# A change to a kernel

A Trainium2 kernel in raw Bass. Each change is traced through the code before it is run; then its result is given, and at the end why.

## The inputs

The reference program's inputs, by name, type and shape:

~~~text
x: float32 [4, 512, 512]
ctx_2048: float32 [4, 512, 512]
mask_BxS2_bk0: bool [4, 512]
L0_attn_q_w: float32 [512, 512]
L0_attn_q_b: float32 [512]
L0_attn_kv_w: float32 [1024, 512]
L0_attn_kv_b: float32 [1024]
L0_attn_o_w: float32 [512, 512]
L0_xattn_gamma: float32 []
L0_ffn_w_gate: float32 [2048, 512]
L0_ffn_w_up: float32 [2048, 512]
L0_ffn_w_down: float32 [512, 2048]
L1_attn_Wqkv: float32 [512, 1536]
L1_attn_bqkv: float32 [1536]
L1_attn_Wo: float32 [512, 512]
L1_attn_bo: float32 [512]
L1_ffn_gate_up_packed: int32 [2816, 64]
L1_ffn_gate_up_scales: float16 [4, 2816]
L1_ffn_down_packed: int32 [512, 176]
L1_ffn_down_scales: float16 [11, 512]
~~~

## The kernel

This version passes the check below. Parts that the changes do not touch are left out, as marked.

~~~python
from contextlib import ExitStack
import concourse.bass as bass
import numpy as np
from concourse import mybir
F32 = mybir.dt.float32
F32R = mybir.dt.float32r
BF16 = mybir.dt.bfloat16
F16 = mybir.dt.float16
I32 = mybir.dt.int32
U32 = mybir.dt.uint32
U8 = mybir.dt.uint8
U16 = mybir.dt.uint16
# ... lines 13 to 15 left out
P = 128
B, S, D = 4, 512, 512
# ... lines 18 to 21 left out
ROUND = 1.5 * 2.0 ** 23
PASSES = ((0, 0), (0, 1), (1, 0))
class Memory:
    def __init__(self, nc, tiles, names, stage):
        self.nc, self.tiles, self.names, self.stage, self.sems = nc, tiles, names, stage, []
    def sbuf(self, name, shape, dt=F32, side="left"):
        return self.tiles.enter_context(self.nc.sbuf_tensor(f"{self.stage}_{name}", shape, dt, side=side))
    def sem(self, name):
        self.sems.append(self.names.enter_context(self.nc.semaphore(f"{self.stage}_{name}")))
        return self.sems[-1]
# ... lines 32 to 38 left out
        for sem in self.sems:
            eng.sem_clear(sem)
class NormTiles:
    def __init__(self, nc, ctx, n):
# ... lines 43 to 45 left out
        self.rstd = ctx.enter_context(nc.sbuf_tensor(f"norm{n}_rstd", [P, NT], F32))
# ... lines 47 to 51 left out
def split_matmuls(pe, bank, lhs, rhs, tiles, before=None):
# ... lines 53 to 60 left out
    for sem, value in waits:
# ... lines 62 to 64 left out
def wait_tile(eng, sem, b, t, per=1, k=None):
# ... lines 66 to 75 left out
class Norm:
# ... lines 77 to 79 left out
        self.power_set, self.summed, self.measured, self.averaged, self.var_ready, self.rstd_ready, self.normed = (
            m.sem(n) for n in ("power_set", "summed", "measured", "averaged", "var_ready", "rstd_ready", "normed"))
# ... lines 82 to 91 left out
    def scale(self, dve, b, tiles=range(NT)):
# ... lines 93 to 99 left out
class TileNorm:
# ... lines 101 to 103 left out
        self.power_set, self.summed, self.measured, self.averaged, self.var_ready, self.rstd_ready, self.normed = (
            m.sem(n) for n in ("power_set", "summed", "measured", "averaged", "var_ready", "rstd_ready", "normed"))
# ... lines 106 to 126 left out
    def shift(self, pool, b, t):
        if not there(b, t):
            return
        i = t % NT
        wait_tile(pool, self.rstd_ready, b, t)
        pool.tensor_scalar(self.var[:, i:i + 1], self.mean_var[:, i, 0:1], self.rstd[:, i:i + 1], -1.0, ALU.mult,
                           ALU.mult).then_inc(self.shift_ready, 1)
    def scale_by_act(self, act, b, t):
# ... lines 135 to 138 left out
        act.activation(self.tile(b, t), self.tile(b, t), ACT.Identity, bias=self.var[:, i:i + 1],
                       scale=self.rstd[:, i:i + 1]).then_inc(self.normed, 1)
    def scale(self, dve, b, t):
# ... lines 142 to 149 left out
def rope_attention(nc, block, names, pairs, x_in, xT_in, qk_wT, v_w, o_wT, qk_bias, qk_bias_turned, v_bias, cos, sin, X, norm_tiles, banks, ident):
    NQ = 2 * NF
    with ExitStack() as ctx:
# ... lines 153 to 156 left out
        bias = m.sbuf("bias", [P, NQ])
# ... lines 158 to 169 left out
        neg = m.sbuf("neg", [P, NT])
        total = m.sbuf("total", [P, NT])
# ... lines 172 to 244 left out
        def _(pool):
            def add(b, o):
# ... lines 247 to 252 left out
                pool.tensor_tensor(qk[:, o % 2], rot[:, o % 2, 0], rot[:, o % 2, 1], ALU.add).then_inc(qk_summed, 1)
# ... lines 254 to 268 left out
        def _(act):
            act.dma_start(columns(w_raw[0], 0), columns(rows(qk_wT[0]), 0)).then_inc(q_loaded[0], 16)
            def x_highs(b, tiles=range(NF)):
                for f in tiles:
# ... lines 273 to 275 left out
                    act.activation(xT[:, 0, f], x_raw[b][:, f], ACT.Copy).then_inc(x_high, 1)
            def w_highs(o):
                w, c = divmod(o, NF)
                act.wait_ge((q_loaded, k_loaded)[w][c], 16)
                act.activation(columns(wT[:, 0, :, w], c), columns(w_raw[w], c), ACT.Copy).then_inc(w_high, 1)
            def qk_highs(b, o):
# ... lines 282 to 284 left out
                act.activation(qkT[:, 0, o], qk[:, o % 2], ACT.Copy).then_inc(qk_high, 1)
            def p_highs(b, t):
                act.wait_ge(p_turned, b * NT + t + 1)
                act.activation(pT[:, 0, t], banks[t][:], ACT.Copy).then_inc(p_high, 1)
# ... lines 289 to 293 left out
            for b in range(B):
# ... lines 295 to 298 left out
                if b == 0:
                    for e in range(NF):
                        act.wait_ge(fold_ready, e + 1)
                        act.activation(fold[:, 0, e], bank("fold", 0, e)[:], ACT.Copy).then_inc(fold_high, 1)
                    act.wait_ge(bias_ready, 1)
                    act.activation(fold_bias[:], bank("bias", 0, 0)[:], ACT.Copy).then_inc(bias_kept, 1)
                for t in range(NT):
                    act.wait_ge(v_biased, b * NT + t + 1)
                    act.activation(v[:, 0, t], v32[:, t % 2], ACT.Copy).then_inc(v_high, 1)
                if b + 1 < B:
                    x_highs(b + 1)
                for t in range(NT):
                    act.wait_ge(neg_ready, b * NT + t + 1)
                    act.activation(probs[:, t], bank("scores", b, t)[:], ACT.Exp, bias=neg[:, t:t + 1],
                                   accum_out=total[:, t:t + 1]).then_inc(probs_ready, 1)
# ... lines 314 to 321 left out
        def _(dve):
# ... lines 323 to 332 left out
            def rotate(b, o):
# ... lines 334 to 337 left out
                dve.scalar_tensor_tensor(out=r[:, 0], in0=source[:], scalar=bias[:, o:o + 1], in1=cosT[:, w],
                                         op0=ALU.add, op1=ALU.mult)
                for half in range(2):
                    to = slice(64 * half, 64 * half + 64)
                    at = slice(64 - 64 * half, 128 - 64 * half)
                    rotated = dve.scalar_tensor_tensor(out=r[to, 1], in0=source[at, :], scalar=bias_turned[to, o:o + 1],
                                                       in1=sinT[to, w], op0=ALU.add, op1=ALU.mult)
# ... lines 345 to 353 left out
            for b in range(B):
# ... lines 355 to 368 left out
                for t in range(NT):
# ... lines 370 to 372 left out
                    dve.tensor_tensor(v32[:, t % 2], bank("v", b, t)[:], fold_bias[:], ALU.add).then_inc(v_biased, 1)
                    dve.wait_ge(v_high, b * NT + t + 1)
                    dve.tensor_tensor(v[:, 1, t], v32[:, t % 2], v[:, 0, t].bitcast(F32), ALU.subtract).then_inc(v_low, 1)
                    if b:
                        norm.scale(dve, b - 1, (t,))
                for t in range(NT):
                    dve.wait_ge(scores_ready, b * NT + t + 1)
                    dve.tensor_reduce(neg[:, t:t + 1], bank("scores", b, t)[:], AX, ALU.max, negate=True).then_inc(neg_ready, 1)
# ... lines 381 to 391 left out
                dve.reciprocal(inverse[:], total[:]).then_inc(inverted, 1)
                dve.wait_ge(inverted, b + 1)
                dve.wait_ge(x_loaded[b], 16)
                for t in range(NT):
                    dve.wait_ge(out_ready, b * NT + t + 1)
                    dve.scalar_tensor_tensor(out=X[:, b, t, :], in0=bank("out", b, t)[:], scalar=inverse[:, t:t + 1],
                                             in1=X[:, b, t, :], op0=ALU.mult, op1=ALU.add).then_inc(norm.summed, 1)
        @block.tensor
        def _(pe):
# ... lines 401 to 438 left out
            to = take("bias", 0, 0)
# ... lines 440 to 467 left out
        return Past(norm, names, m.sems)
class TernaryWeights:
# ... lines 470 to 475 stand in the diff
        self.first = m.sbuf("first", [P, self.CHUNK], BF16, side="right")
        self.sums = m.sbuf("sums", [P, 3, 8], side="right")
        self.sums2 = m.sbuf("sums2", [P, 3], side="right")
        self.mean = m.sbuf("mean", [P, 3], side="right")
# ... lines 480 to 487 stand in the diff
        self.homes = [self.first[:]] + halves[:7]
    def load(self, sp, n, sources):
        w, c = divmod(n, 4)
        columns = rows(sources[w])[:, :, c * D:(c + 1) * D] if w < 2 else rows(sources[w])[:, 4 * c:4 * c + 4]
        sp.dma_start(self.chunks[n].rearrange("p (k n) -> p k n", k=4), columns).then_inc(self.loaded[n], 16)
    def sum(self, act, n, half, junk=None):
        w, c = divmod(n, 4)
        junk = self.first[:].bitcast(F32) if junk is None else junk
        act.wait_ge(self.loaded[n], 16)
        act.wait_ge(self.summed, 2 * n + half)
        act.activation(junk, self.chunks[n][:, half * 1024:half * 1024 + 1024], ACT.Abs,
                       accum_out=self.sums[:, w, 2 * c + half:2 * c + half + 1]).then_inc(self.summed, 1)
    def total(self, dve, of, n):
        dve.wait_ge(self.summed, 8 * of.stop)
        dve.tensor_reduce(self.sums2[:, of], self.sums[:, of], AX, ALU.add).then_inc(self.totals, 1)
    def means(self, dve, of, bank, n):
        dve.wait_ge(self.spread, n)
# ... lines 505 to 519 stand in the diff
    SCALE = 64 ** -0.5
    def __init__(self, nc, names, ctx_in, X):
        m = self.m = Memory(nc, None, names, "pairs")
# ... lines 523 to 533 left out
    def load(self, sp, g):
        b, pair = divmod(g, NT)
        for half in range(2):
            for h in range(2):
                to, at = slice(64 * half, 64 * half + 64), slice(64 * h, 64 * h + 64)
                sp.dma_start(self.xd[to, g % 2, h], self.X[at, b, pair, :]).then_inc(self.loaded[g % 2], 16)
                sp.dma_start(self.cd[to, g % 2, h],
                             self.ctx_in[b, pair * P + 64 * h:pair * P + 64 * h + 64]).then_inc(self.loaded[g % 2], 16)
# ... lines 542 to 559 left out
def head_attention(nc, block, names, past, pairs, start, ctxT_in, gamma_in, w_ternary, weights, X, norm_tiles, banks, ident):
    DH, NH = 64, 2
    TILES = NH * NF
    PAIRS = B * NT
# ... lines 564 to 576 stand in the diff
        xS, cH, cL = pairs.xS, pairs.cH, pairs.cL
        cT = m.sbuf("cT", [P, 2, NF, S])
        probs = m.sbuf("probs", [P, 4, D])
        pT = m.sbuf("pT", [P, 2, NH, NF, D])
        neg = m.sbuf("neg", [P, 2, TILES])
        total = m.sbuf("total", [P, 2, TILES])
        inverse = m.sbuf("inverse", [P, 2, TILES])
        spread = m.sbuf("spread", [P, 2, D])
# ... lines 585 to 590 stand in the diff
        scores_ready, neg_ready, probs_ready, p_turned, kept_by_act, kept_by_dve = (
            m.sem(n) for n in ("scores_ready", "neg_ready", "probs_ready", "p_turned", "kept_by_act", "kept_by_dve"))
        inverted, o_ready, spread_ready, spread_kept, scaled = (
            m.sem(n) for n in ("inverted", "o_ready", "spread_ready", "spread_kept", "scaled"))
        def kept(n):
            g, k = divmod(n, TILES)
            before = sum(j in BY_ACT for j in range(k))
# ... lines 598 to 605 left out
        def _(sp):
            past.over(sp)
            sp.dma_start(gamma[:], gamma_in.to_broadcast([P, 1])).then_inc(gamma_loaded, 16)
            for g in range(PAIRS):
                b, pair = divmod(g, NT)
                if g >= 2:
# ... lines 612 to 614 left out
                    pairs.load(sp, g)
# ... lines 616 to 620 left out
                    sp.dma_start(cT[:, b % 2], rows(ctxT_in[b])).then_inc(cT_loaded[b % 2], 16)
                if FIRST_LOAD <= g < FIRST_LOAD + 8:
# ... lines 623 to 630 stand in the diff
            past.over(pool)
            pool.memset(weights.ones[:], 1.0).then_inc(weights.ones_set, 1)
            pool.wait_ge(norm.power_set, 1)
            def add(g):
                b, pair = divmod(g, NT)
                pool.wait_ge(scaled, g + 1)
                pool.tensor_tensor(X[:, b, pair, :], part[:, g % 2], X[:, b, pair, :], ALU.add).then_inc(norm.summed, 1)
            for g in range(PAIRS + 1):
# ... lines 639 to 643 left out
                if g:
                    add(g - 1)
# ... lines 646 to 651 stand in the diff
            for n in range(ALL + TILES + 1):
                g, k = divmod(n, TILES)
                t = n - LAG
                if 0 <= t < ALL and t % TILES in BY_ACT:
# ... lines 656 to 659 left out
                    act.activation(to, source, ACT.Copy).then_inc(kept_by_act, 1)
                if n < ALL:
# ... lines 662 to 664 left out
                    act.activation(probs[:, n % 4], banks[n % 3][:], ACT.Exp, bias=neg[:, g % 2, k:k + 1],
                                   accum_out=total[:, g % 2, k:k + 1]).then_inc(probs_ready, 1)
                if k == 0 and g >= 2:
                    j = g - 2
                    act.wait_ge(spread_ready, j + 1)
                    if j >= 2:
                        act.wait_ge(scaled, j - 1)
# ... lines 672 to 681 stand in the diff
            norm.constants(dve)
            for n in range((PAIRS + 1) * TILES + 2):
                g, k = divmod(n, TILES)
                if (g, k) in PAST_STATISTICS_AT:
                    past.norm.statistics(dve, B - 1, PAST_STATISTICS_AT.index((g, k)))
# ... lines 687 to 690 left out
                if (g, k) in PAST_SCALE_AT:
                    past.norm.scale(dve, B - 1, (PAST_SCALE_AT.index((g, k)),))
                if n < ALL:
                    dve.wait_ge(scores_ready, n + 1)
                    dve.tensor_reduce(neg[:, g % 2, k:k + 1], banks[n % 3][:], AX, ALU.max, negate=True).then_inc(neg_ready, 1)
                t = n - LAG
                if 0 <= t < ALL and t % TILES not in BY_ACT:
# ... lines 698 to 702 left out
                if k == 2 and 1 <= g <= PAIRS:
# ... lines 704 to 707 left out
                    dve.reciprocal(inverse[:, j % 2], total[:, j % 2]).then_inc(inverted, 1)
                if k == 1 and 2 <= g <= PAIRS + 1:
# ... lines 710 to 712 left out
                    if j >= 2:
                        dve.wait_ge(norm.summed, j - 1)
                    dve.tensor_tensor(part[:, j % 2], banks[5 + j % 2][:], spread[:, j % 2], ALU.mult).then_inc(scaled, 1)
                if k == 3 and 2 <= g <= PAIRS:
                    norm.statistics(dve, 0, g - 2)
                if k == 4 and 4 <= g <= PAIRS:
                    norm.scale(dve, 0, g - 4)
                if (g, k) == (PAIRS, 5):
# ... lines 721 to 736 stand in the diff
                g, k = divmod(n, TILES)
                h, q = divmod(k, NF)
                if n < ALL:
# ... lines 740 to 747 left out
                if g == MEANS and k == 3:
                    pe.wait_ge(weights.ones_set, 1)
                    pe.wait_ge(weights.totals, 1)
                    pe.wait_ge(spread_kept, g - 1)
                    pe.matmul(banks[7][:, 0:2], weights.ones[:], weights.sums2[:, 0:2], start=True,
                              stop=True).then_inc(weights.spread, 1)
                t = n - LAG
                if 0 <= t < ALL:
                    pe.wait_ge(probs_ready, t + 1)
                    if t >= 2:
                        pe.wait_ge(*kept(t - 2))
# ... lines 759 to 762 left out
                if g >= 1 and k in (4, 6):
                    j, f0 = g - 1, k - 4
                    b, pair = divmod(j, NT)
                    if f0 == 0:
                        pe.wait_ge(cT_loaded[b % 2], 16 * (b // 2 + 1))
                        pe.wait_ge(*kept(j * TILES + 5))
                        pe.wait_ge(*kept(j * TILES + 7))
                        if j >= 2:
                            pe.wait_ge(scaled, j - 1)
                    for f in (f0, f0 + 1):
                        for hh in range(NH):
                            at = slice(DH * hh, DH * hh + DH)
                            last = pe.matmul(banks[5 + j % 2][at, :], cT[:, b % 2, f, pair * P + DH * hh:pair * P + DH * hh + DH],
                                             pT[:, j % 2, hh, f], start=f == 0, stop=f == NF - 1)
                    if f0 == 2:
# ... lines 778 to 782 left out
                        if g == MEANS:
                            pe.wait_ge(weights.measured, 1)
                        for qq in range(NF):
                            for hh in range(NH):
                                at = slice(DH * hh, DH * hh + DH)
# ... lines 788 to 792 left out
class TernaryStart:
# ... lines 794 to 796 left out
    def __init__(self, nc, names, weights, hadamard, X, banks, ident):
# ... lines 798 to 800 left out
        self.weights, self.hadamard, self.X, self.banks, self.ident = weights, hadamard, X, banks, ident
# ... lines 802 to 805 left out
        self.peak, self.step_x, self.rate = (self.place(n, [P, NT], F32, 32) for n in ("peak", "step_x", "rate"))
        self.steps = self.place("steps", [P, NT, 2], F32, 32)
        self.had_loaded, self.eye_ready = m.sem("had_loaded"), m.sem("eye_ready")
        self.peaked, self.stepped, self.rated, self.q_shifted, self.q_ready, self.q_turned, self.qT_ready = (
            m.sem(n) for n in ("peaked", "stepped", "rated", "q_shifted", "q_ready", "q_turned", "qT_ready"))
# ... lines 811 to 817 left out
    def quantized(self, dve, t):
        i = slice(t % NT, t % NT + 1)
# ... lines 820 to 826 left out
        dve.reciprocal(self.rate[:, i], self.step_x[:, i]).then_inc(self.rated, 1)
        dve.tensor_scalar(self.steps[:, t % NT], self.weights.mean[:, 0:2], self.step_x[:, i], None, ALU.mult)
        dve.wait_ge(self.rated, t + 1)
        dve.tensor_scalar(self.q32[:], x, self.rate[:, i], ROUND, ALU.mult, ALU.add).then_inc(self.q_shifted, 1)
# ... lines 831 to 833 left out
        dve.tensor_scalar(self.q[:, t % 2], self.q32[:], ROUND + self.QB - 1, ROUND, ALU.min,
# ... lines 835 to 842 left out
    def keep_q(self, act, t, bank=None):
        act.wait_ge(self.q_turned, t + 1)
        source = (self.banks[5][:] if bank is None else bank).bitcast(BF16)
        act.activation(self.qT[:, t % 2].rearrange("p f n -> p (f n)"), source[:, 0:D], ACT.Copy).then_inc(self.qT_ready, 1)
class CausalStart:
    DH, GH = 32, 4
    SCALE = DH ** -0.5
# ... lines 850 to 853 left out
    def __init__(self, nc, names, begin, top, gpsimd_copies, wqkv, qk_bias, X, banks, ident):
        m = self.m = Memory(nc, None, names, "causal_start")
        self.nc, self.begin, self.end, self.top, self.bottom = nc, begin, begin, top, top
        self.wqkv, self.qk_bias, self.X, self.banks, self.ident = wqkv, qk_bias, X, banks, ident
# ... lines 858 to 862 left out
        self.bias, self.extra = self.left("bias", [P, 2 * NF]), self.left("extra", [P, NT * GH])
        self.mask, self.lowest = self.left("mask", [P, P], I32), self.left("lowest", [P, 1])
        self.neg, self.total = self.left("neg", [P, 2, NT * GH]), self.left("total", [P, 2, NT * GH])
# ... lines 866 to 872 left out
        self.bias_loaded, self.warmed, self.masks, self.scaled_bias = (
            m.sem(n) for n in ("bias_loaded", "warmed", "masks", "scaled_bias"))
# ... lines 875 to 893 left out
    def load_bias(self, sp):
        sp.dma_start(self.bias[:], self.qk_bias).then_inc(self.bias_loaded, 16)
    def w_highs(self, act, n):
        w, c = self.PIECES[n]
        act.wait_ge(self.w_loaded[n], 16)
        act.activation(self.piece(self.wH, w, c), self.piece(self.raw, w, c), ACT.Copy,
                       scale=self.SCALE if w == 0 else 1.0).then_inc(self.w_high, 1)
# ... lines 901 to 910 left out
    def wait_split(self, pe, w, c):
        if w == 0:
            pe.wait_ge(self.q_low, c + 1)
        else:
            pe.wait_ge(self.kv_low, self.BY_GPSIMD.index((w, c)) + 1)
    def warm(self, act):
        act.wait_ge(self.bias_loaded, 16)
        act.activation(self.extra[:, 0:1], self.bias[:, 0:1], ACT.Exp).then_inc(self.warmed, 1)
    def scale_bias(self, dve):
        dve.wait_ge(self.warmed, 1)
        dve.tensor_scalar(self.bias[:, 0:NF], self.bias[:, 0:NF], self.SCALE, None, ALU.mult).then_inc(self.scaled_bias, 1)
    def turn_x(self, pe, f):
        transpose_tiles(pe, self.banks[f], self.X[:, 0][:, :, f * P:(f + 1) * P], self.ident).then_inc(self.x_turned, 1)
    def x_highs(self, act, f):
        act.wait_ge(self.x_turned, f + 1)
        act.activation(self.xT[:, 0, f], self.banks[f][:], ACT.Copy).then_inc(self.x_high, 1)
# ... lines 927 to 929 left out
    def project(self, pe, j):
        self.wait_split(pe, j, 0)
        pe.wait_ge(self.x_low, NF)
        w, at = (self.wH, self.wL), slice(j * D, j * D + P)
        split_matmuls(pe, self.banks[j][:], lambda a, k: w[a][:, k, at], lambda c, k: self.xT[:, c, k], NF).then_inc(self.qk_ready, 1)
    def column(self, G, j):
        return self.bias[:, j * NF + G % NF:j * NF + G % NF + 1]
    def high(self, act, G, j, bank):
# ... lines 938 to 943 left out
        act.activation(self.qk[:, j, 0], bank[:], ACT.Identity, bias=self.column(G, j)).then_inc(self.qk_high, 1)
    def low(self, dve, G, j, bank):
        dve.wait_ge(self.qk_high, 2 * G + j + 1)
        dve.scalar_tensor_tensor(out=self.qk[:, j, 1], in0=bank[:], scalar=self.column(G, j),
                                 in1=self.qk[:, j, 0].bitcast(F32), op0=ALU.add, op1=ALU.subtract).then_inc(self.qk_low, 1)
# ... lines 949 to 964 left out
def ternary_ffn(nc, block, names, past, start, then, w_ternary, weights, X, norm_tiles, banks, ident):
    FF = 4 * D
    NA = FF // P
    CH = FF // D
# ... lines 969 to 972 left out
    with ExitStack() as ctx:
# ... lines 974 to 991 left out
        down_home = [w_down[:, 4 * c:4 * c + 4].rearrange("p k n -> p (k n)") for c in range(CH)]
# ... lines 993 to 1000 left out
        def butterflies(eng, src, dst, h):
            s, d = halves(src, h), halves(dst, h)
            eng.tensor_tensor(d[:, :, 0], s[:, :, 0], s[:, :, 1], ALU.add)
# ... lines 1004 to 1025 left out
        def emptied(kind, t, i):
            return {"yT": (yT_ready, 2 * t + i + 1), "zT": (zT_ready, CH * t + i + 1), "y": (y_kept, CH * t + i + 1),
                    "qT": (qT_ready, t + 1)}[kind]
# ... lines 1029 to 1037 stand in the diff
                then.load_weights(sp, n)
            sp.wait_ge(z_ready, CH * TILES)
            then.load_bias(sp)
# ... lines 1041 to 1043 left out
        def _(pool):
            past.over(pool)
            for t in range(TILES):
# ... lines 1047 to 1055 left out
                norm.shift(pool, 0, t - 3)
# ... lines 1057 to 1061 left out
                then.stack(pool, 0, j, 1)
            for t in (LAST - 2, LAST - 1):
                norm.root(pool, 0, t)
# ... lines 1065 to 1076 stand in the diff
                act.activation(silu[:, c % 2], banks[c % 2][:], ACT.Silu, scale=steps[:, t % NT, 0:1]).then_inc(silu_ready, 1)
                if (t, c) in SUM_AT:
                    n, half = divmod(SUM_AT.index((t, c)), 2)
                    weights.sum(act, 8 + n, half, y[:, 0:1024])
            def keep_yT(t):
                if not tile(t):
                    return
                for g in range(2):
# ... lines 1085 to 1087 left out
                    act.activation(yT_of(t)[:, 8 * g:8 * g + 8].rearrange("p a n -> p (a n)"),
                                   bank("yT", t, g)[:].bitcast(BF16), ACT.Copy).then_inc(yT_ready, 1)
            def keep_zT(t):
                if not tile(t):
                    return
                for g in range(CH):
# ... lines 1094 to 1096 left out
                    act.activation(zT[:, 4 * g:4 * g + 4].rearrange("p a n -> p (a n)"), bank("zT", t, g)[:],
                                   ACT.Copy).then_inc(zT_ready, 1)
            def keep_y(t):
                if not tile(t):
                    return
                for c in range(CH):
# ... lines 1103 to 1105 left out
                    act.activation(y_of(t)[:, c * D:(c + 1) * D], bank("y", t, c)[:], ACT.Copy).then_inc(y_kept, 1)
            def shift_y(t):
                if not tile(t):
                    return
                act.wait_ge(y_rated, t + 1)
                act.activation(y_of(t), y_of(t), ACT.Copy, scale=rate_y[:, t % NT:t % NT + 1], bias=ROUND).then_inc(y_shifted, 1)
# ... lines 1112 to 1120 stand in the diff
                if tile(t + 1) and t >= 0:
                    n = t + 1
# ... lines 1123 to 1131 stand in the diff
                shift_y(t - 2)
            for t in range(-1, TILES):
                step(t)
# ... lines 1135 to 1151 left out
        def _(dve):
# ... lines 1153 to 1157 left out
            def round_weights(n):
                weights.shift(dve, n)
                weights.clip(dve, n)
# ... lines 1161 to 1182 left out
            def peaks(t):
                if not tile(t):
                    return
                i = slice(t % NT, t % NT + 1)
# ... lines 1187 to 1192 left out
                if t == 0:
                    dve.wait_ge(weights.measured, 2)
                dve.tensor_scalar(down_step[:, i], step_y[:, i], weights.mean[:, 2:3], NORMAL, ALU.mult, ALU.mult)
            def add_down(t):
# ... lines 1197 to 1200 left out
                dve.scalar_tensor_tensor(out=x, in0=banks[4][:], scalar=down_step[:, t % NT:t % NT + 1], in1=x,
                                         op0=ALU.mult, op1=ALU.add).then_inc(norm.summed, 1)
            def round_y(t):
# ... lines 1204 to 1207 left out
                    dve.wait_ge(y_turned, 2 * t)
                dve.tensor_scalar(yq[:], y_of(t), ROUND + QB - 1, ROUND, ALU.min, ALU.subtract).then_inc(yq_ready, 1)
# ... lines 1210 to 1239 stand in the diff
                    then.x_lows(dve, 0)
                    then.x_lows(dve, 1)
                    round_y(t - 2)
# ... lines 1243 to 1270 left out
        def _(pe):
# ... lines 1272 to 1277 left out
            def gate_up(t, c):
                if not tile(t):
                    return
                n = CH * t + c
                if c == 0:
                    pe.wait_ge(qT_ready, t + 1)
                for to, w, ready, freed in ((banks[c % 2], gate, gate_ready, silu_ready), (banks[2 + c % 2], up, up_ready, z_ready)):
                    if n >= 2:
                        pe.wait_ge(freed, n - 1)
                    if t == 0:
                        pe.wait_ge(weights.kept, (CH if w is up else 0) + c + 1)
                    for k in range(NF):
                        last = pe.matmul(to[:], qT[:, t % 2, k], w[c][:, k], start=k == 0, stop=k == NF - 1)
                    last.then_inc(ready, 1)
            def turn_y(t):
                if not tile(t):
                    return
                pe.wait_ge(yq_ready, t + 1)
                for g in range(2):
                    to = take("yT", t, g).bitcast(BF16)
                    for a in range(8):
                        last = pe.transpose(to[:, a * P:(a + 1) * P], yq[:, (8 * g + a) * P:(8 * g + a + 1) * P], eye16[:])
                    last.then_inc(y_turned, 1)
            def turn_z(t):
                if not tile(t):
                    return
                pe.wait_ge(butterfly, 3 * (t + 1))
                for g in range(CH):
                    to = take("zT", t, g)
                    for k in range(4):
                        last = pe.transpose(to[:, k * P:(k + 1) * P], z2[:, t % 2, (4 * g + k) * P:(4 * g + k + 1) * P], ident)
                    last.then_inc(z_turned, 1)
# ... lines 1310 to 1318 left out
            def down(t):
                if not tile(t):
# ... lines 1321 to 1344 stand in the diff
                    start.turn_q(pe, t + 1, take("qT", t + 1, 0))
                if t == LAST:
# ... lines 1347 to 1355 left out
            turn_y(LAST - 2)
            turn_z(LAST - 1)
            down(LAST - 2)
            products(LAST - 1)
            turn_z(LAST)
            then.project(pe, 0)
            products(LAST)
            turn_y(LAST - 1)
            then.project(pe, 1)
            down(LAST - 1)
            turn_y(LAST)
            down(LAST)
        return Past(norm, names, m.sems)
def causal_attention(nc, block, names, past, first, start, v_bias, wo, bo_row, later, own_head, X, norm_tiles, banks, ident):
# ... lines 1370 to 1389 left out
    with ExitStack() as ctx:
# ... lines 1391 to 1393 left out
        mask, lowest, neg, total, weight = first.mask, first.lowest, first.neg, first.total, first.weight
# ... lines 1395 to 1403 left out
        spread = m.sbuf("spread", [P, S])
# ... lines 1405 to 1407 left out
        bo = spread[:]
# ... lines 1409 to 1424 left out
        later_tiles = slice(0, LATER)
# ... lines 1426 to 1433 left out
        def exps_done(n):
            G, k = divmod(n, STEPS)
            return G * NT * GH + sum(HEADS[:k + 1])
        def unit_kept(n):
            G, u = divmod(n, NU)
            first = sum(one in BY_ACT for one in range(u))
# ... lines 1440 to 1442 left out
        def tile(n):
# ... lines 1444 to 1447 left out
            return view, i, h, heads, slice(i * GH + h, i * GH + h + heads)
# ... lines 1449 to 1454 left out
        def _(sp):
# ... lines 1456 to 1468 left out
            start.load(sp)
        @block.gpsimd
        def _(pool):
# ... lines 1472 to 1482 left out
            for G in range(1, GROUPS + 1):
# ... lines 1484 to 1486 left out
                if G % NF in (2, 0):
# ... lines 1488 to 1493 left out
                    for t in (0, 1) if G % NF else (2, 3):
                        pool.tensor_tensor(X[:, past_b, t, :], X[:, past_b, t, :], o_bias[:], ALU.add).then_inc(biased, 1)
# ... lines 1496 to 1499 left out
        def _(act):
            past.over(act)
            def x_highs(b, f, bank):
                act.wait_ge(x_turned, b * NF + f + 1)
                act.activation(xT[:, 0, f], banks[bank][:], ACT.Copy).then_inc(x_high, 1)
            def keep(G, u):
                act.wait_ge(p_turned, G * NU + u + 1)
                act.wait_ge(values_done, G)
                i, j = UNITS[u]
                act.activation(pT[:, ROW[j] + i - j].rearrange("p h t -> p (h t)"), banks[3 + (G * NU + u) % 2][:],
                               ACT.Copy).then_inc(kept_by_act, 1)
            def keep_v(b, t):
                act.wait_ge(v_ready, b * NT + t + 1)
                act.wait_ge(values_done, b * NF)
                act.activation(v[:, t], banks[6 + t % 2][:], ACT.Copy).then_inc(v_kept, 1)
            def exps(n):
# ... lines 1516 to 1522 left out
                for one in range(heads):
                    at = columns.start + one
                    act.activation(probs_of(i)[:, h + one], view[:, one], ACT.Exp, bias=neg[:, G % 2, at:at + 1],
                                   accum_out=total[:, G % 2, at:at + 1]).then_inc(probs_ready, 1)
            def own_weights(G):
                act.wait_ge(*((counted, G) if G else (counts, NT + 1)))
                act.activation(own_columns, by_tile(neg[:, G % 2, later_tiles]), ACT.Exp,
                               bias=lowest[:, 0:1]).then_inc(weights_ready, 1)
            def keep_spread(G):
# ... lines 1532 to 1534 left out
                act.activation(spread[:], banks[7][:], ACT.Copy).then_inc(spread_kept, 1)
            for n in range(GROUPS * STEPS + 10):
                G, k = divmod(n, STEPS)
                b, g = divmod(G, NF)
                for u in BY_ACT:
                    if (k - TURN[u] - 1) % STEPS == 0 and 0 <= (n - TURN[u] - 1) // STEPS < GROUPS:
                        keep((n - TURN[u] - 1) // STEPS, u)
# ... lines 1542 to 1558 left out
        def _(dve):
# ... lines 1560 to 1564 left out
            def keep(G, u):
                dve.wait_ge(p_turned, G * NU + u + 1)
                dve.wait_ge(values_done, G)
                i, j = UNITS[u]
                dve.tensor_copy(pT[:, ROW[j] + i - j].rearrange("p h t -> p (h t)"),
                                banks[3 + (G * NU + u) % 2][:]).then_inc(kept_by_dve, 1)
            def tops(n):
# ... lines 1572 to 1581 left out
                if i == NT - 1:
                    dve.tensor_reduce(neg[:, G % 2, columns], view, AX, ALU.max, negate=True).then_inc(neg_ready, 1)
                else:
                    dve.tensor_reduce(neg[:, G % 2, columns], view, AX, ALU.max, negate=True).then_inc(tops_ready, 1)
# ... lines 1586 to 1588 left out
            def invert(G):
# ... lines 1590 to 1597 left out
                dve.tensor_tensor(old[:, later_tiles], old[:, later_tiles], extra[:, later_tiles],
                                  ALU.add).then_inc(wholed, 1)
# ... lines 1600 to 1846 left out
class Fp4Weights:
# ... lines 1848 to 1857 left out
        self.shift = m.sbuf("shift", [P, 1], I32)
# ... lines 1859 to 1864 left out
    def load(self, sp, i, gu_packed):
        words = gu_packed.rearrange("(g j) i c -> j g i c", g=self.NG)
        if i >= self.ROOM:
            sp.wait_ge(self.packed, i - self.ROOM + 1)
        for nibble in range(4):
            sp.dma_start(self.raw[32 * nibble:32 * nibble + 32, :, i % self.ROOM],
                         words[:, :, i]).then_inc(self.loaded[i % self.ROOM], 16)
# ... lines 1872 to 1898 left out
class MemoryStart:
    def __init__(self, nc, names, ctx_in, ctxT_in, mask_in, X, banks, ident):
        m = self.m = Memory(nc, None, names, "start")
        self.ctx_in, self.ctxT_in, self.mask_in, self.X, self.banks, self.ident = ctx_in, ctxT_in, mask_in, X, banks, ident
# ... lines 1903 to 1925 left out
    def load(self, sp):
        for k in range(NF):
            self.key_piece(sp, 0, k)
        self.load_mask(sp, 0)
        for k in range(NT):
            self.value_piece(sp, 0, k)
# ... lines 1932 to 1943 left out
def memory_attention(nc, block, names, past, start, weights, then, fp4_in, X, norm_tiles, banks, ident):
    SCALE = D ** -0.5
# ... lines 1946 to 1952 left out
    with ExitStack() as stack:
# ... lines 1954 to 1964 left out
        neg = m.sbuf("neg", [P, NT])
        total = m.sbuf("total", [P, NT])
# ... lines 1967 to 2104 left out
        def _(dve):
# ... lines 2106 to 2136 left out
            def add(s):
# ... lines 2138 to 2230 left out
class Fp4Start:
# ... lines 2232 to 2235 left out
        self.weights, self.d_packed, self.d_scales, self.banks, self.ident = weights, d_packed, d_scales, banks, ident
# ... lines 2237 to 2248 left out
    def load(self, sp):
        sp.dma_start(self.d_raw[:], self.d_packed).then_inc(self.d_loaded, 16)
        sp.dma_start(self.d_scale[:], self.d_scales.to_broadcast([4, 32, 5, D])).then_inc(self.ds_loaded, 16)
# ... lines 2252 to 2262 left out
def fp4_ffn(nc, block, names, past, start, weights, out, X, norm_tiles, banks, ident):
# ... lines 2264 to 2269 left out
    with ExitStack() as stack:
# ... lines 2271 to 2297 left out
        def scale(n, g, half):
# ... lines 2299 to 2403 left out
        def _(dve):
# ... lines 2405 to 2453 left out
            def add(k):
# ... lines 2455 to 2511 left out
        def _(pe):
# ... lines 2513 to 2528 left out
            def gate_up(n, half):
                b, i = divmod(n, NI)
                for g in range(NG):
                    if half:
                        pe.wait_ge(*((gate_odd, 2 * n + g // 2 + 1) if g % 2 else (gate_even, 2 * n + g // 2 + 1)))
                    elif i:
                        up_emptied(n - 1, g)
                    else:
                        pe.wait_ge(x_high, NG * b + g + 1)
                        pe.wait_ge(x_low, NG * b + g + 1)
                        if n == 0 and g == 2:
                            past.over(pe)
                    sums(n, g, half, (gate_ready, up_ready)[half])
# ... lines 2542 to 2581 left out
def decoder_kernel(nc, ins, out):
    with ExitStack() as ctx:
# ... lines 2584 to 2586 left out
        banks = [ctx.enter_context(nc.psum_tensor(f"bank{n}", [P, 512], F32)) for n in range(8)]
# ... lines 2588 to 2590 left out
        with nc.Block() as block:
# ... lines 2592 to 2608 left out
            with ExitStack() as shared:
# ... lines 2610 to 2612 left out
                w_ternary = (i["w_gate"], i["w_up"], i["w_down"])
# ... lines 2614 to 2703 left out
~~~

## The check

Each version is built for the chip and then run in the instruction-level simulator with its race detector on. The run must end, and the outputs must be finite and agree with the reference within bounds. A version can fail by a data race, a semaphore race, a deadlock, NaN or inf, wrong values, a read of memory that it has not written, or a refusal by the build. The simulator fills memory that was never written with NaN and refuses most reads of bytes that still belong to an earlier tile.

## Change 1, to the kernel above

~~~diff
--- before.py
+++ after.py
@@ -470,6 +470,8 @@
     FF = 4 * D
     CHUNK = FF
     EPS = 1e-5
+    SHIFT_BY_ACT = (0, 1, 2, 10, 11)
+    CLIP_BY_POOL = (3, 4, 5, 6, 7)
     def __init__(self, nc, ctx, names):
         m = self.m = Memory(nc, ctx, names, "weights")
         self.raw = [m.sbuf(f"raw{w}", [P, 4, self.CHUNK], side="right") for w in range(2)]
@@ -480,8 +482,10 @@
         self.rate = m.sbuf("rate", [P, 3], side="right")
         self.ones = m.sbuf("ones", [P, P], side="right")
         self.loaded = [m.sem(f"loaded_{n}") for n in range(12)]
-        self.ones_set, self.summed, self.totals, self.spread, self.measured, self.rated, self.shifted, self.clipped, self.kept = (
-            m.sem(n) for n in ("ones_set", "summed", "totals", "spread", "measured", "rated", "shifted", "clipped", "kept"))
+        self.ones_set, self.summed, self.totals, self.spread, self.measured, self.rated, self.kept = (
+            m.sem(n) for n in ("ones_set", "summed", "totals", "spread", "measured", "rated", "kept"))
+        self.shifted_by_act, self.shifted_by_dve, self.clipped_by_pool, self.clipped_by_dve = (
+            m.sem(n) for n in ("shifted_by_act", "shifted_by_dve", "clipped_by_pool", "clipped_by_dve"))
         raw = [self.raw[n // 4][:, n % 4] for n in range(8)]
         self.chunks = raw + [raw[n] for n in (2, 3, 6, 7)]
         halves = [raw[n].bitcast(BF16)[:, h * self.CHUNK:(h + 1) * self.CHUNK] for n in (0, 1, 4, 5) for h in range(2)]
@@ -505,15 +509,30 @@
         dve.tensor_scalar(self.mean[:, of], bank, 1.0 / float(self.FF * D), self.EPS, ALU.mult, ALU.max).then_inc(self.measured, 1)
         dve.wait_ge(self.measured, n)
         dve.reciprocal(self.rate[:, of], self.mean[:, of]).then_inc(self.rated, 1)
+    def shifted(self, n):
+        if n in self.SHIFT_BY_ACT:
+            return self.shifted_by_act, self.SHIFT_BY_ACT.index(n) + 1
+        return self.shifted_by_dve, n + 1 - sum(k < n for k in self.SHIFT_BY_ACT)
+    def clipped(self, n):
+        if n in self.CLIP_BY_POOL:
+            return self.clipped_by_pool, self.CLIP_BY_POOL.index(n) + 1
+        return self.clipped_by_dve, n + 1 - sum(k < n for k in self.CLIP_BY_POOL)
     def shift(self, dve, n):
         dve.wait_ge(self.rated, n // 8 + 1)
         dve.tensor_scalar(self.chunks[n], self.chunks[n], self.rate[:, n // 4:n // 4 + 1], ROUND, ALU.mult,
-                          ALU.add).then_inc(self.shifted, 1)
+                          ALU.add).then_inc(self.shifted_by_dve, 1)
+    def shift_by_act(self, act, n):
+        act.wait_ge(self.rated, n // 8 + 1)
+        act.activation(self.chunks[n], self.chunks[n], ACT.Copy, scale=self.rate[:, n // 4:n // 4 + 1],
+                       bias=ROUND).then_inc(self.shifted_by_act, 1)
     def clip(self, dve, n):
-        dve.wait_ge(self.shifted, n + 1)
-        dve.tensor_scalar(self.chunks[n], self.chunks[n], ROUND + 1, ROUND - 1, ALU.min, ALU.max).then_inc(self.clipped, 1)
+        dve.wait_ge(*self.shifted(n))
+        dve.tensor_scalar(self.chunks[n], self.chunks[n], ROUND + 1, ROUND - 1, ALU.min, ALU.max).then_inc(self.clipped_by_dve, 1)
+    def clip_by_pool(self, pool, n):
+        pool.wait_ge(*self.shifted(n))
+        pool.tensor_scalar(self.chunks[n], self.chunks[n], ROUND + 1, ROUND - 1, ALU.min, ALU.max).then_inc(self.clipped_by_pool, 1)
     def keep(self, act, n, home=None):
-        act.wait_ge(self.clipped, n + 1)
+        act.wait_ge(*self.clipped(n))
         act.wait_ge(self.kept, n)
         act.activation(self.homes[n] if home is None else home, self.chunks[n], ACT.Copy, bias=-ROUND).then_inc(self.kept, 1)
 class HeadPairs:
@@ -564,13 +583,15 @@
     ALL = PAIRS * TILES
     LAG = 3
     BY_ACT = (1, 3, 4, 6, 7)
-    FIRST_LOAD, FIRST_SUM, MEANS = 1, 3, 13
+    FIRST_LOAD, FIRST_SUM, MEANS = 1, 3, 11
     PAST_STATISTICS_AT = ((0, 3), (0, 5), (0, 7), (1, 0))
     PAST_SCALE_AT = ((3, 0), (3, 2), (3, 5), (3, 7))
     CLEAR_AT = PAIRS - NT + 1
-    SHIFT_AT = ((14, 2), (14, 7), (15, 6), (16, 2))
-    CLIP_AT = ((14, 6), (15, 2), (15, 7), (16, 6))
-    KEEP_AT = ((15, 5), (16, 1), (16, 3), (16, 6))
+    SHIFT_BY_ACT_AT = {(11, 7): 0, (12, 3): 1, (12, 7): 2}
+    CLIP_AT = {(12, 6): 0, (13, 2): 1, (13, 6): 2}
+    SHIFT_AT = {(14, 2): 3, (14, 6): 4, (15, 2): 5, (15, 6): 6, (16, 2): 7}
+    CLIP_BY_POOL_AT = {13: (3, 4), 14: (5, 6), 15: (7,)}
+    KEEP_AT = {(13, 3): 0, (13, 7): 1, (14, 5): 2, (15, 1): 3, (15, 5): 4, (16, 1): 5, (16, 3): 6, (16, 6): 7}
     with ExitStack() as ctx:
         m = Memory(nc, ctx, names, "heads")
         pairs.room(m)
@@ -585,6 +606,7 @@
         part = m.sbuf("part", [P, 2, D])
         gamma = m.sbuf("gamma", [P, 1])
         gamma_eye = m.sbuf("gamma_eye", [P, P])
+        warmed = m.sbuf("warmed", [P, 1])
         norm = TileNorm(m, X, norm_tiles)
         gamma_loaded, gamma_ready = m.sem("gamma_loaded"), m.sem("gamma_ready")
         cT_loaded = [m.sem(f"cT_loaded_{slot}") for slot in range(2)]
@@ -623,8 +645,8 @@
                     weights.load(sp, g - FIRST_LOAD, w_ternary)
             sp.wait_ge(pairs.stacked, PAIRS)
             start.load_hadamard(sp)
-            for n in (8, 9):
-                sp.wait_ge(weights.kept, n - 5)
+            for n, kept_first in ((8, 3), (9, 4), (10, 7)):
+                sp.wait_ge(weights.kept, kept_first)
                 weights.load(sp, n, w_ternary)
         @block.gpsimd
         def _(pool):
@@ -646,6 +668,8 @@
                 if g + 2 < PAIRS:
                     pairs.lows(pool, g + 2)
                 norm.root(pool, 0, g - 2)
+                for n in CLIP_BY_POOL_AT.get(g, ()):
+                    weights.clip_by_pool(pool, n)
         @block.scalar
         def _(act):
             past.over(act)
@@ -672,10 +696,13 @@
                     act.activation(spread[:, j % 2], banks[7][:], ACT.Copy).then_inc(spread_kept, 1)
                 if k in (3, 5) and FIRST_SUM <= g < FIRST_SUM + 8:
                     weights.sum(act, g - FIRST_SUM, (3, 5).index(k))
+                if (g, k) in SHIFT_BY_ACT_AT:
+                    weights.shift_by_act(act, SHIFT_BY_ACT_AT[g, k])
                 if (g, k) in KEEP_AT:
-                    weights.keep(act, KEEP_AT.index((g, k)))
+                    weights.keep(act, KEEP_AT[g, k])
+                if n == ALL:
+                    act.activation(warmed[:], neg[:, 0, 0:1], ACT.Silu)
             start.keep_q(act, 0)
-            weights.keep(act, 4)
         @block.vector
         def _(dve):
             past.over(dve)
@@ -721,16 +748,14 @@
                     norm.scale(dve, 0, PAIRS - 3)
                 if (g, k) == (PAIRS, 7):
                     start.quantized(dve, 0)
-                    weights.shift(dve, 4)
-                    weights.clip(dve, 4)
                 if g == MEANS - 1 and k == 6:
                     weights.total(dve, slice(0, 2), 1)
                 if g == MEANS and k == 5:
                     weights.means(dve, slice(0, 2), banks[7][:, 0:2], 1)
                 if (g, k) in SHIFT_AT:
-                    weights.shift(dve, SHIFT_AT.index((g, k)))
+                    weights.shift(dve, SHIFT_AT[g, k])
                 if (g, k) in CLIP_AT:
-                    weights.clip(dve, CLIP_AT.index((g, k)))
+                    weights.clip(dve, CLIP_AT[g, k])
         @block.tensor
         def _(pe):
             for n in range(ALL + TILES):
@@ -1029,9 +1054,8 @@
         @block.sync
         def _(sp):
             past.over(sp)
-            for n in (10, 11):
-                sp.wait_ge(weights.kept, n - 3)
-                weights.load(sp, n, w_ternary)
+            sp.wait_ge(weights.kept, 8)
+            weights.load(sp, 11, w_ternary)
             sp.wait_ge(weights.kept, 12)
             sp.wait_ge(up_ready, CH * TILES)
             for n in range(4):
@@ -1065,12 +1089,10 @@
         @block.scalar
         def _(act):
             past.over(act)
-            SUM_AT = ((0, 2), (0, 3), (1, 0), (1, 1), (1, 2), (1, 3), (2, 0), (2, 1))
+            SUM_AT = ((0, 0), (0, 1), (0, 2), (0, 3), (1, 0), (1, 1), (1, 2), (1, 3))
             def silus(t, c):
                 if not tile(t):
                     return
-                if t == 0 and c:
-                    weights.keep(act, 4 + c)
                 act.wait_ge(gate_ready, CH * t + c + 1)
                 if CH * t + c >= 2:
                     act.wait_ge(z_ready, CH * t + c - 1)
@@ -1112,9 +1134,15 @@
             def step(t):
                 silus(t, 0)
                 silus(t, 1)
+                if t == 3:
+                    weights.shift_by_act(act, 11)
                 keep_yT(t - 3)
                 keep_zT(t - 2)
                 silus(t, 2)
+                if t == 2:
+                    weights.shift_by_act(act, 10)
+                if t == 3:
+                    weights.keep(act, 9, down_home[1])
                 norm.scale_by_act(act, 0, t - 4)
                 keep_y(t - 2)
                 silus(t, 3)
@@ -1123,9 +1151,8 @@
                     if n >= 2:
                         act.wait_ge(up_ready, CH * (n - 1))
                     start.keep_q(act, n, bank("qT", n, 0)[:])
-                if t in (2, 3):
-                    for n in (2 * t + 4, 2 * t + 5):
-                        weights.keep(act, n, down_home[n - 8])
+                for n in {2: (8,), 3: (10, 11)}.get(t, ()):
+                    weights.keep(act, n, down_home[n - 8])
                 if t == LAST:
                     for f in range(NF):
                         then.x_highs(act, f)
@@ -1210,30 +1237,31 @@
             def step(t):
                 z_chunk(t, 0)
                 if t == 0:
-                    round_weights(7)
                     quantized(1)
+                if t == 2:
+                    weights.total(dve, slice(2, 3), 2)
+                if t == 3:
+                    weights.clip(dve, 10)
                 butterfly_stage(t - 1, 0)
                 z_chunk(t, 1)
+                if t == 2:
+                    weights.means(dve, slice(2, 3), banks[4][:, 0:1], 2)
+                    round_weights(8)
                 butterfly_stage(t - 1, 1)
-                if t == 2:
-                    weights.total(dve, slice(2, 3), 2)
                 z_chunk(t, 2)
                 if t > 0:
                     quantized(t + 1)
+                if t == 2:
+                    round_weights(9)
+                if t == 3:
+                    weights.clip(dve, 11)
                 butterfly_stage(t - 1, 2)
                 if t == -1:
-                    for n in (5, 6):
-                        round_weights(n)
                     past.norm.statistics(dve, 0, TILES - 1)
                 if t in (0, 1):
                     past.norm.scale(dve, 0, TILES - 2 + t)
                 if t == 2:
                     dve.wait_ge(past.norm.normed, TILES)
-                if t == 2:
-                    weights.means(dve, slice(2, 3), banks[4][:, 0:1], 2)
-                if t in (2, 3):
-                    for n in (2 * t + 4, 2 * t + 5):
-                        round_weights(n)
                 z_chunk(t, 3)
                 peaks(t - 2)
                 if t == LAST:
@@ -1321,24 +1349,25 @@
                     return
                 if t == 0:
                     pe.wait_ge(weights.measured, 2)
-                    pe.wait_ge(weights.kept, 12)
                 else:
                     pe.wait_ge(norm.summed, t)
                 for g in range(2):
                     pe.wait_ge(yT_ready, 2 * t + g + 1)
                     for a in range(8 * g, 8 * g + 8):
+                        if t == 0 and a % 4 == 0:
+                            pe.wait_ge(weights.kept, 9 + a // 4)
                         last = pe.matmul(banks[4][:], yT_of(t)[:, a], w_down[:, a], start=a == 0, stop=a == NA - 1)
                 last.then_inc(down_ready, 1)
             def step(t):
                 gate_up(t, 0)
                 gate_up(t, 1)
-                turn_y(t - 3)
-                turn_z(t - 2)
-                gate_up(t, 2)
                 if t == 2:
                     pe.wait_ge(weights.totals, 2)
                     pe.matmul(banks[4][:, 0:1], weights.ones[:], weights.sums2[:, 2:3], start=True,
                               stop=True).then_inc(weights.spread, 1)
+                turn_y(t - 3)
+                turn_z(t - 2)
+                gate_up(t, 2)
                 products(t - 2)
                 gate_up(t, 3)
                 if tile(t + 1) and t >= 0:
~~~

### Trace

1. Hunks in order.
 - Weights constants: `SHIFT_BY_ACT`, `CLIP_BY_POOL`.
 - Weights semaphores: `shifted` and `clipped` are split by engine, two names net more.
 - Weights methods: index helpers, `shift_by_act`, `clip_by_pool`; `keep` waits `clipped(n)`.
 - Head constants: `MEANS` 13 to 11, new schedules for chunks 0–7.
 - Head `warmed` [P,1] in SBUF.
 - Head SP: load of chunk 10 joins 8 and 9.
 - Head Pool: clips at g 13–15.
 - Head ACT: shifts 0–2, keeps 0–7, a `Silu` at n == `ALL`; the tail `keep(act, 4)` is gone.
 - Head DVE: shift and clip of 4 after `quantized` gone; lookups by dict.
 - FFN SP: only chunk 11 loads here.
 - FFN ACT: `SUM_AT` two chunks earlier, keeps 5–7 gone, shifts 10 and 11, keep 9 moved.
 - FFN DVE: rounds 5–7 gone; total, means, rounds 8 and 9, clips 10 and 11 moved.
 - FFN PE: per-chunk `kept` waits in `down`; bank 4 column-sum matmul before `turn_y`.

2. Semaphore counts. `shifted(0..2)` gives by_act 1, 2, 3. `shifted(3)` is 3+1−3 = 1 by DVE, 7 gives 5, 8 gives 6, 9 gives 7; 10 and 11 give by_act 4 and 5. DVE issues shifts 3,4,5,6,7,8,9 and ACT 0,1,2,10,11, so each count names its chunk. `clipped(0..2)` is by_dve 1–3, 3–7 by_pool 1–5, 8 is 8+1−5 = 4, and 11 is 7. DVE clips 0,1,2,8,9,10,11; Pool 3..7. Every one of the four semaphores has one incrementing engine, so different increments cannot meet one wait.

3. Means at g = 11. Are the sums done? `FIRST_SUM` 3 puts the last sum (n=7, half 1) on ACT at (10,5). DVE `total` at (10,6) waits `summed` 16, and ACT (10,5) needs only earlier `neg_ready`. PE at (11,3) waits `totals` 1 and `spread_kept` 10; ACT at (11,0) has j = 9 and raises it to 10. DVE at (11,5) waits `spread` 1 and reads bank 7; PE at (11,6) waits `measured` 1 before writing bank 7 again. Bank 7 is ordered on both sides.

4. Operands. `act.activation(..., ACT.Copy, scale=self.rate[...], bias=ROUND)` has a [P,1] scale and an immediate bias, the form of `shift_y`. The Trainium skill's ScalarE page says scale and bias are one fused multiply-add applied before the function, so one rounding replaces two; only near-ties of the ternary rounding could move. `pool.tensor_scalar` min/max works on fp32 in SBUF; Pool touches no PSUM. `warmed` reads `neg[:, 0, 0:1]`, last written by DVE at g = 14, k = 0, and ACT's `Exp` there used it; DVE writes `neg` only for n < `ALL`. The bytes are written and stay still.

5. Chunks 0–7 on ACT and DVE. ACT shifts 0 at (11,7) after `rated` 1 from DVE (11,5); DVE clips it at (12,6); ACT keeps it at (13,3). Chunk 1: (12,3), (13,2), (13,7). Chunk 2: (12,7), (13,6), (14,5). Each wait points to an earlier iteration. `keep(0)` writes `first`, once the sums' junk: clipped ← shifted ← `rated` ← `totals` ← `summed` 16 orders it.

6. Can Pool's clips stall the loop? At g=13 Pool does `add(12)` (needs `scaled` 13, DVE (14,1)), `lows(15)`, `root(11)`, then clip 3 (DVE (14,2)) and clip 4 (DVE (14,6)). DVE (14,3) statistics of tile 12 need `add(12)`, which precedes the clips. Iteration 14: `add(13)` needs DVE (15,1), clips 5 and 6 need (15,2) and (15,6). DVE (15,3) needs `add(13)`, before those clips; (15,4) scales tile 11, rooted at 13. Iteration 15: `add(14)` at DVE (16,1), `root(13)`, clip 7 after DVE (16,2). DVE (16,3) needs `add(14)`, (16,5) needs `root(13)`, both ahead of clip 7. `lows` ends at g = 13, before any clip. The DVE wait `norm.summed, j - 1` at (17,1) asks 14, from iteration 14. ACT keeps 3..7 at (15,1), (15,5), (16,1), (16,3), (16,6) wait for clips gated by DVE (14,2), (14,6), (15,2), (15,6), (16,2). No circle appears. Lines 639–643 are left out and stay undecided.

7. Aliased homes. Homes 1..7 are raw0 h0, raw0 h1, raw1 h0, raw1 h1, raw4 h0, raw4 h1, raw5 h0. `keep(3)` overwrites raw1 after `keep(1)` read it; `keep(5)` writes raw4 after `keep(4)`; `keep(7)` writes raw5 after `keep(5)`; `act.wait_ge(self.kept, n)` orders each. Loads: chunk 8 into raw2 at `kept` 3, 9 into raw3 at 4, 10 into raw6 at 7, 11 into raw7 at 8. Each equals the index of the chunk that last used the bytes, plus one. `gate_up` at t = 0 wants `kept` up to 8, now all supplied by the head stage, so the removed keeps 5–7 leave no unmet wait.

8. FFN sums. `SUM_AT` maps (0,0),(0,1) to chunk 8, up to (1,2),(1,3) for 11, each waiting its own `loaded`. SP issues load 11 after `kept` 8, without needing ACT's sums. Junk is `y[:, 0:1024]`; its next writer, `keep_y(0)`, is in step 2 after `products(0)`, which PE issues after waiting `totals` 2, hence after `summed` 24. The first junk write moves from (0,2) to (0,0); what `past.over(act)` covers is in left-out lines, though the `silu` write just before it stands under the same guard.

9. Step 2 across engines. PE does `gate_up(2,0)`, `gate_up(2,1)` (needs `z_ready` 8, the end of step 1), then waits `totals` 2. DVE gives it after `z_chunk(2,0)`, which wants ACT `silus(2,0)` and that PE output; `summed` 24 is finished at ACT (1,3). Might ACT block it? ACT's `keep_zT(0)` waits for PE `turn_z(0)`, after the matmul, but `silus(2,0)` and `silus(2,1)` come before. DVE `z_chunk(2,1)` then `means` gets `spread` 2, and `rated` becomes 2. `round_weights(8)` follows, its clip waiting by_dve 6. PE `gate_up(2,2)` asks `z_ready` 9, already given. ACT `silus(2,2)` then shifts 10 with `rated` 2 present; `silus(2,3)` asks `z_ready` 10, `z_chunk(2,1)`. `keep(8)` follows clip 8 (by_dve 4).

10. Step 3. DVE after `z_chunk(3,0)` clips 10 on by_act 4 from step 2. ACT shifts 11 after `silus(3,1)`; DVE clips 11 after `z_chunk(3,2)`, which needs ACT `silus(3,2)`. Between lie `keep_yT(0)` and `keep_zT(1)`: `round_y(0)` needs `shift_y(0)` at the end of ACT step 2, after `keep(8)` only; `turn_z(1)` needs the stages of step 2. `keep(9)` waits by_dve 5, from step 2. Keeps 10 and 11 come late in step 3, before `shift_y(1)`. No engine waits for its own later work.

11. `down(0)`: a = 0, 4, 8, 12 wait `kept` 9, 10, 11, 12, and `down_home[c]` covers a = 4c..4c+3, so each block of four is written before its first matmul. Bank 4 held the column sum; `measured` 2 closes the DVE read before the `start=a == 0` matmul overwrites it. The loop's `down` comes after `turn_q`, so `keep_q(4)` is not held behind it.

12. Space: `warmed` adds four bytes a partition and there are two more semaphores; no total can be formed.

13. Forecast. No fault follows from the printed lines. The riskiest access is Pool's late clip against in-place DVE shifts and aliased homes, closed by `pool.wait_ge(*self.shifted(n))` and `act.wait_ge(*self.clipped(n))`; next is the earlier bank 4 matmul, closed by `pe.wait_ge(weights.totals, 2)` and the `measured` wait in `down`. The remaining risk lies in left-out lines: `over`, Pool 639–643 and the space left. A pass is expected.

Verdict before the run: it passes the check (chance of passing: 86 in 100).

### Result

The version passed the check.

## Why change 1 passed

A near version deadlocked:

~~~text
DeadlockException: Deadlock detected!
simulate(): machine quiescent with 9 timeline(s) still parked — deadlock:
  Core 0: DVE waits for ACT, ACT waits for PL, PL waits for DVE.
  Core 0: DVE is stuck at I-4210 (EventSemaphore, just before kernel.py:742): heads_spread_kept (Sem215) is 15 and must be >= 16. ACT I-3516 (Activation, kernel.py:696) would add 1, but comes 3 instructions after I-3512, where ACT is stuck.
  Core 0: ACT is stuck at I-3512 (EventSemaphore, just before kernel.py:537): weights_clipped_by_pool (Sem183) is 4 and must be >= 5. PL I-2778 (TensorScalarPtr, kernel.py:533) would add 1, but comes 3 instructions after I-2772, where PL is stuck.
[cut]
~~~

From that version to this one:

~~~diff
--- before.py
+++ after.py
@@ -591,5 +591,5 @@
     CLIP_AT = {(12, 6): 0, (13, 2): 1, (13, 6): 2}
     SHIFT_AT = {(14, 2): 3, (14, 6): 4, (15, 2): 5, (15, 6): 6, (16, 2): 7}
-    CLIP_BY_POOL_AT = {14: (3, 4), 15: (5, 6), 16: (7,)}
+    CLIP_BY_POOL_AT = {13: (3, 4), 14: (5, 6), 15: (7,)}
     KEEP_AT = {(13, 3): 0, (13, 7): 1, (14, 5): 2, (15, 1): 3, (15, 5): 4, (16, 1): 5, (16, 3): 6, (16, 6): 7}
     with ExitStack() as ctx:
@@ -646,5 +646,5 @@
             sp.wait_ge(pairs.stacked, PAIRS)
             start.load_hadamard(sp)
-            for n, kept_first in ((8, 3), (9, 4), (10, 7), (11, 8)):
+            for n, kept_first in ((8, 3), (9, 4), (10, 7)):
                 sp.wait_ge(weights.kept, kept_first)
                 weights.load(sp, n, w_ternary)
@@ -1055,4 +1055,6 @@
         def _(sp):
             past.over(sp)
+            sp.wait_ge(weights.kept, 8)
+            weights.load(sp, 11, w_ternary)
             sp.wait_ge(weights.kept, 12)
             sp.wait_ge(up_ready, CH * TILES)
~~~

It could most easily have broken at Pool's clip of chunk 7, queued behind `add`.

In the near version, Pool at g = 16 runs `add(15)` before that clip. `add(15)` waits `scaled` 16, given by DVE at (17,1). There DVE sits parked with `heads_spread_kept` 15, needing 16. ACT would give the sixteenth at (17,0), but it is stuck in `keep(7)` at (16,6), waiting `weights_clipped_by_pool` 5 with 4 reached. Pool's own wait is cut from the message; likely it is `pool.wait_ge(scaled, g + 1)`.

Here `CLIP_BY_POOL_AT = {13: (3, 4), 14: (5, 6), 15: (7,)}` puts clip 7 behind `add(14)`. That needs `scaled` 15 from DVE (16,1), hence `spread_kept` 15 from ACT (16,0), six steps before `keep(7)`. Its shift, at DVE (16,2), follows (16,1). Moving by one group closes the circle nowhere: clips 3 and 4 need ACT (14,0) and clips 5 and 6 need ACT (15,0), before their keeps from (15,1) and (16,1).

The Trainium skill's PSUM page calls the ScalarE, VectorE and GpSimdE queues strict FIFO, so on these three engines a wait early in an iteration holds all behind it. The message confirms the three-engine circle.

On a chip. No chip run of this version is shown, and a pass in the simulator leaves that open.

The trace in hindsight. The forecast was right. Step 6 decided it: it placed clip 7 behind `add(14)` and DVE (16,2). It left out one edge: DVE (16,1) needs `spread_kept` 15 from ACT (16,0), the edge whose counterpart one group later, from ACT (17,0) to DVE (17,1), closes the near version's circle.

Step 3 is false in "needs only earlier `neg_ready`": `sum` itself waits `self.loaded[n]`, and ACT's loop also waits `spread_ready` and `scaled` before (10,5). Step 9 is false in "with `rated` 2 present": `silus(2,2)` asks `z_ready` 9, while `means` follows `z_chunk(2,1)`, so `act.wait_ge(self.rated, n // 8 + 1)` may have to block. Step 10 is false in "after `keep(8)` only": `shift_by_act(act, 10)` also comes before `shift_y(0)`.

Step 11's place for `down` after `turn_q`, and step 4's "one rounding replaces two", rested on left-out lines or a guess. The pass settles in the simulator the doubts over `over` and Pool's left-out lines, and it settles the one over space.

To carry over. When work moves to an engine whose loop starts each iteration with a wait, follow that wait through every engine that feeds it, and check that none of them must first pass the wait on the moved work.
